# A change to a kernel

A Trainium2 kernel in raw Bass. Each change is traced through the code before it is run; then its result is given, and at the end why.

## The inputs

From the reference program:

~~~python
kernel_name = 'mk_adaln_d1_jaxref_r4_5d569c'
~~~

The reference program's inputs, by name, type and shape:

~~~text
L0_attn_x: float32 [4, 2048, 256]
L0_attn_head_dim_mask: int32 [128]
L0_attn_w_q: float32 [256, 128]
L0_attn_w_k: float32 [256, 128]
L0_attn_w_v: float32 [256, 128]
L0_attn_w_o: float32 [128, 256]
L0_ffn_shared_gate: float32 [512, 256]
L0_ffn_shared_up: float32 [512, 256]
L0_ffn_shared_down: float32 [256, 512]
L0_ffn_gate_w: float32 [8, 256, 512]
L0_ffn_up_w: float32 [8, 256, 512]
L0_ffn_down_w: float32 [8, 512, 256]
L0_ffn_router_w: float32 [8, 256]
L0_ffn_routing_bias: float32 [8]
L0_c: float32 [4, 256]
L0_wmod: float32 [256, 1536]
~~~

## The kernel

This version passes the check below. Parts that the changes do not touch are left out, as marked.

~~~python
from contextlib import ExitStack
import numpy as np
import concourse.bass as bass
from concourse import mybir
F32 = mybir.dt.float32
F32R = mybir.dt.float32r
BF16 = mybir.dt.bfloat16
I32 = mybir.dt.int32
U32 = mybir.dt.uint32
ALU = mybir.AluOpType
ACT = mybir.ActivationFunctionType
AX_X = mybir.AxisListType.X
P = 128
# ... lines 14 to 23 left out
def attention_phase(nc, d, x, cT_in, wmod, wqkv, wo, mask, router_w, router_bias):
    NB, S, H = x.shape
# ... lines 26 to 33 left out
    HALF = NT // 2
    RING = 3 * HALF
    QS = NG + 1
    with ExitStack() as ctx:
        sb = lambda n, s, t: ctx.enter_context(nc.sbuf_tensor(n, s, t))
        sem = lambda n: ctx.enter_context(nc.semaphore(n))
# ... lines 40 to 73 left out
        rstd = sb("rstd", [P, 3, 2], F32)
# ... lines 75 to 83 left out
        pT_hi = sb("pT_hi", [P, RING, GQ], F32R)
        pT_lo = sb("pT_lo", [P, RING, GQ], F32R)
# ... lines 86 to 141 left out
        def ring(G, k):
            return (NT * G + k) % RING
# ... lines 144 to 157 left out
        def _(sp):
# ... lines 159 to 167 left out
            def store_piece(i):
                sp.wait_ge(piece_split, 2 * i + 2)
                o = W * (i % 3)
                for part, src in enumerate((piece_hi[:].bitcast(F32), piece_raw[:])):
                    sp.dma_start(d.w_parts[i // 3, :, part, o:o + W], src).then_inc(piece_out, 16)
# ... lines 173 to 178 left out
            sp.dma_start(rows[:, :, :],
                         d.mod_d.rearrange("o (b n) -> o b n", b=NB)[:, :, 0:3 * H].to_broadcast([P, NB, 3 * H])
                         ).then_inc(rows_moved, 16)
            sp.dma_start(d.rw_raw[:], router_w).then_inc(d.router_loaded, 16)
            sp.dma_start(d.bias[:], router_bias.to_broadcast([P, d.E])).then_inc(d.router_loaded, 16)
# ... lines 184 to 210 left out
        def _(pool):
            d.set_constants(pool)
            def reciprocal_deviation(m):
                pool.wait_ge(stats_done, 4 * m + 4)
                pool.tensor_scalar(veps[:, m % 3, :], mv[:, m % 3, :, 1], EPS, None, ALU.add).then_inc(rstd_done, 1)
                pool.wait_ge(rstd_done, 2 * m + 1)
                pool.tensor_tensor(rstd[:, m % 3, :], veps[:, m % 3, :], d.minus_half[:, 0:2],
                                   ALU.pow).then_inc(rstd_done, 1)
            def normalise(m):
                pool.wait_ge(rstd_done, 2 * m + 2)
                for t in range(2):
                    pool.tensor_scalar(XS[:, m % 3, t, :], XS[:, m % 3, t, :], mv[:, m % 3, t, 0:1],
                                       rstd[:, m % 3, t:t + 1], ALU.subtract, ALU.mult).then_inc(xhat_done, 1)
# ... lines 224 to 257 left out
            pool.tensor_scalar(row_buf[:, 1, 0:H], row_buf[:, 1, 0:H], 1.0, None, ALU.add).then_inc(row_fix, 1)
# ... lines 259 to 288 left out
        def _(act):
            def turned(m):
# ... lines 291 to 293 left out
                for c in range(HC):
                    act.activation(vt[:, m % 2, GQ * c:GQ * c + GQ], x_home(m)[:, GQ * c:GQ * c + GQ], ACT.Identity,
                                   scale=mod_cols[:, 1, c, m // NG:m // NG + 1],
                                   bias=mod_cols[:, 0, c, m // NG:m // NG + 1]).then_inc(vt_done, 1)
# ... lines 298 to 304 left out
            def values_queries_high(m):
                act.wait_ge(vq_mm, m + 1)
                act.activation(v_of(m)[0], two_tiles(vq_home(m)[:, 0:GQ]), ACT.Copy).then_inc(vq_hi_done, 1)
                act.activation(q_of(m)[0], vq_home(m)[:, GQ:2 * GQ], ACT.Copy, scale=SCALE).then_inc(vq_hi_done, 1)
# ... lines 309 to 313 left out
            act.activation(ce[:], cT[:], ACT.Exp, scale=-1.0).then_inc(silu_c, 1)
# ... lines 315 to 331 left out
            def exps(G, c, h):
                t = 2 * G + c
                act.wait_ge(max_done, 4 * t + 4)
                act.activation(prob[:, c, PAIR * h:PAIR * h + PAIR], s_pair[h][:], ACT.Exp,
                               bias=negmax[:, c:c + 1], accum_out=esum[:, G % 2, c, h:h + 1]).then_inc(exp_done, 1)
# ... lines 337 to 536 left out
        def _(dve):
# ... lines 538 to 544 left out
            def normalise(m):
                dve.wait_ge(rstd_done, 2 * m + 2)
                for t in range(2):
                    dve.tensor_scalar(XS[:, m % 3, t, :], XS[:, m % 3, t, :], mv[:, m % 3, t, 0:1],
                                      rstd[:, m % 3, t:t + 1], ALU.subtract, ALU.mult).then_inc(xhat_done, 1)
# ... lines 550 to 568 left out
            dve.tensor_scalar(ce[:], ce[:], 1.0, None, ALU.add).then_inc(silu_c, 1)
# ... lines 570 to 578 left out
            dve.tensor_scalar(mod_cols[:, 1], cols[:, 1], 1.0, None, ALU.add).then_inc(mod_fix, 1)
# ... lines 580 to 618 left out
            def denominators(G):
                dve.wait_ge(exp_done, 4 * G + 4)
                dve.tensor_reduce(den[:, G % 2, :], esum[:, G % 2, :, :], AX_X, ALU.add).then_inc(den_done, 1)
# ... lines 622 to 626 left out
            def residual(G):
# ... lines 628 to 630 left out
                for c in range(2):
                    tile = XR[:, G % 3, c, :]
                    dve.scalar_tensor_tensor(out=tile, in0=y_bank[:, H * c:H * c + H],
                                             scalar=rden[:, G % 2, c:c + 1], in1=tile,
                                             op0=ALU.mult, op1=ALU.add).then_inc(x1_done, 1)
# ... lines 636 to 690 left out
def gated_blocks(ctx, nc, d, tag, count, H, I, streams=1):
    HC, IC = H // P, I // P
    f = Namespace()
    sb = lambda n, s, t: ctx.enter_context(nc.sbuf_tensor(f"{tag}_{n}", s, t))
    sem = lambda n: ctx.enter_context(nc.semaphore(f"{tag}_{n}"))
    f.bank = [ctx.enter_context(nc.psum_tensor(f"{tag}_bank{i}", [P, 512], F32)) for i in range(8)]
# ... lines 697 to 708 left out
    f.part = part = lambda t, m, par: t[:, par, 0:f.columns_at(m), :].rearrange("p c t -> p (c t)")
# ... lines 710 to 744 left out
    def act_rows_high(act, m, par):
        act.wait_ge(f.xT_mm, m + 1)
        act.activation(part(xT_hi, m, par), x_bank[:, 0:P * f.columns_at(m)], ACT.Copy).then_inc(f.xT_hi_done, 1)
# ... lines 748 to 753 left out
    def dve_rows_low(dve, m, par):
        dve.wait_ge(f.xT_hi_done, m + 1)
        dve.tensor_tensor(part(xT_lo, m, par), x_bank[:, 0:P * f.columns_at(m)], part(xT_hi, m, par).bitcast(F32),
# ... lines 757 to 769 left out
def join_statistics(dve, d, b):
# ... lines 771 to 773 left out
    gap, both, squares = d.mean_gap[:, tb], d.mean_sum[:, tb], d.squares[:, tb]
    dve.tensor_tensor(gap, mean(0), mean(1), ALU.subtract).then_inc(d.moments, 1)
    dve.tensor_tensor(both, mean(0), mean(1), ALU.add).then_inc(d.moments, 1)
    dve.tensor_tensor(squares, second(0), second(1), ALU.add).then_inc(d.moments, 1)
    dve.wait_ge(d.moments, 5 * b + 3)
    dve.scalar_tensor_tensor(out=gap, in0=gap, scalar=(d.row - 4) / 4.0, in1=gap,
                             op0=ALU.mult, op1=ALU.mult).then_inc(d.moments, 1)
    dve.wait_ge(d.moments, 5 * b + 4)
    dve.tensor_tensor(squares, squares, gap, ALU.add).then_inc(d.moments, 1)
def deviations(pool, d, b):
    tb = slice(d.TB * b, d.TB * b + d.TB)
    pool.wait_ge(d.moments, 5 * b + 5)
    pool.tensor_scalar(d.mean_gap[:, tb], d.squares[:, tb], 1.0 / (d.row - 4), EPS, ALU.mult, ALU.add
                       ).then_inc(d.rstd_done, 1)
    pool.wait_ge(d.rstd_done, 2 * b + 1)
    pool.tensor_tensor(d.rstd[:, tb], d.mean_gap[:, tb], d.minus_half[:], ALU.pow).then_inc(d.rstd_done, 1)
def offsets(dve, d, first, last):
    tb = slice(d.TB * first, d.TB * last + d.TB)
    dve.wait_ge(d.rstd_done, 2 * last + 2)
    dve.scalar_tensor_tensor(out=d.offset[:, tb], in0=d.mean_sum[:, tb], scalar=-0.5, in1=d.rstd[:, tb],
                             op0=ALU.mult, op1=ALU.mult).then_inc(d.offset_done, 1)
def keep_busy(pe, d, out, n):
    for _ in range(n):
        pe.matmul(out[:, 0:4 * P].rearrange("p (k n) -> p k n", k=4), d.before[:],
                  d.ones[:].unsqueeze(1).to_broadcast([P, 4, P]), start=True, stop=True)
def columns_of(parts, lo_at, o, n):
    return lambda c: parts[:, o + n * c:o + n * c + n], lambda c: parts[:, lo_at + o + n * c:lo_at + o + n * c + n]
def ffn_phase(nc, d, out):
    E, I, W, ROW = d.E, d.I, d.piece, d.row
    H = ROW - 4
    HC, IC = H // P, I // P
    NB, NT, TB = d.NB, d.NT, d.TB
    T = P * NT
    STEPS = d.steps
    ALL = STEPS + d.extra
    B = d.blocks
    NBLK = B - 1
    L0 = ALL + NBLK
    LATE = NT - ALL
    GROUPS = len(d.groups)
    GS = STEPS // GROUPS
    RING = d.ring
    C = 2
    CHUNKS = NT // C
    SLOTS = 8
    PIECE = I
    PIECES = 6 * W // PIECE
    Z, rows = d.Z, d.mod_rows
    with ExitStack() as ctx:
        sb = lambda n, s, t: ctx.enter_context(nc.sbuf_tensor(n, s, t))
        sem = lambda n: ctx.enter_context(nc.semaphore(n))
        f = gated_blocks(ctx, nc, d, "f", L0 + LATE, H, I, streams=2)
        f.columns_at = lambda m: 2 * HC if isinstance(m, int) and m < STEPS else HC
# ... lines 827 to 833 stand in the diff
        of_two = lambda ap: ap.rearrange("p (a n) -> p a n", a=2)
# ... lines 835 to 842 stand in the diff
        y, late_norm, late_vt = (of_two(more[:, o + 2 * H * k:o + 2 * H * k + 2 * H]) for k in range(3))
        assert o + 6 * H <= 2 * SLOT
        rstd, offset = d.rstd, d.offset
        ride = sb("ride", [P, 2, 4], F32)
        is_first = sb("is_first", [P, 2], F32)
        score = sb("score", [P, 2], F32)
# ... lines 849 to 855 stand in the diff
        best1, code1, best2, code2, total, gap, place2 = (
            sb(n, [P, GS, 2], F32) for n in ("best1", "code1", "best2", "code2", "total", "gap", "place2"))
        base = sb("base", [P, GROUPS + 1, E], F32)
        place_i = sb("place_i", [P, 2, NT], I32)
        count = sb("count", [P, E], F32)
        nblocks = sb("nblocks", [P, E], F32)
        ends = sb("ends", [P, E], F32)
        starts = sb("starts", [P, E + 1], F32)
        moved = sb("moved", [P, E + 1], F32)
        jump = sb("jump", [P, E], F32)
        PLAN_GROUP = GROUPS - 3
        behind = h_rows[PLAN_GROUP % RING].rearrange("p s t h -> p (s t h)")[:, 0:B * E].rearrange(
            "p (m e) -> p m e", e=E)
        over = behind[:, 0:d.most, :].rearrange("p m e -> p (m e)").rearrange("p (e m) -> p e m", e=E)
        moved_by = sb("moved_by", [P, B], F32)
        expert_of = sb("expert_of", [1, B + 2], F32)
        packed = sb("packed", [1, 3, B // 2], F32)
        free_i = sb("free_i", [1, E], I32)
        x_loaded, gate_loaded = d.x_loaded, sem("s_gate_loaded")
        router_split, offset_done = d.router_split, d.offset_done
        norm_done, scaled_done, rows_ready = sem("norm_done"), sem("scaled_done"), sem("rows_ready")
        single_done, vt_done = sem("single_done"), sem("f_vt_done")
        gy_done, biased_done = sem("gy_done"), sem("biased_done")
        logit_mm, logit_done, prob_done = sem("logit_mm"), sem("logit_done"), sem("prob_done")
        route, rank_mm, placed = sem("route"), sem("rank_mm"), sem("placed")
        sent = [sem(f"sent{i}") for i in range(RING)]
        free_known, padded, plan = sem("free_known"), sem("padded"), sem("plan")
        h_in = [sem("h_in0"), sem("h_in1")]
        y_sent = [sem("y_sent0"), sem("y_sent1")]
        y_copied, ride_done, told = sem("y_copied"), sem("ride_done"), sem("told")
        y_in = [sem(f"y_in{i}") for i in range(SLOTS)]
        y_sum = [sem(f"y_sum{i}") for i in range(SLOTS)]
        gated_done, out_done, stored = sem("gated"), sem("out_done"), sem("stored")
        block = ctx.enter_context(nc.Block())
        CHOSEN = 12
        SCORED = CHOSEN + 6
        ROUTE = SCORED + 6
        PLAN = 20 + E - 1
        ONCE = 16 * 2 * 2 * GS
        LOG_E = E.bit_length() - 1
        CLOSE = GROUPS - 2
        shared_weights = [columns_of(d.w_shared, 3 * W, W * k, n) for k, n in enumerate((I, I, H))]
        y_v = d.y_rows[0:2 * T, :].rearrange("(k t p) h -> k p t h", k=2, p=P)
        half = lambda j, par: j // 2 if isinstance(j, int) else (j - par) // 2
        def at(j):
            return slice(j, j + 1) if isinstance(j, int) else ds(j, 1)
        def steps(eng, step):
            for j in range(4):
                step(j, j % 2)
            with eng.Fori(2, NBLK // 2 - 1) as i:
                step(2 * i, 0)
                step(2 * i + 1, 1)
            for j in range(NBLK // 2 * 2 - 2, NBLK):
                step(j, j % 2)
        def both_halves(m, o):
            b = m // TB
            return rows[:, b:b + NB // 2 + 1:NB // 2, o:o + H]
        def rows_at(m):
            return h_rows[m // GS % RING][:, :, m % GS, 0:H]
# ... lines 915 to 923 stand in the diff
            return m if m < ALL else m - NBLK
        @block.sync
        def _(sp):
            sp.dma_start(rows[:, :, 0:H], d.mod_d.rearrange("o (b n) -> o b n", b=NB)[:, :, 3 * H:4 * H]
                         .to_broadcast([P, NB, H])).then_inc(gate_loaded, 16)
            for j in range(2):
                for k in range(HC):
                    src = d.mod_d.rearrange("o (b j c p) -> p (o j) c b", b=NB, j=4, c=HC)[:, j + 1, k, :]
                    sp.dma_start(d.mod_cols[:, j, k, :], src, allow_slow_non_contiguous=True).then_inc(gate_loaded, 16)
            for semaphore, value in d.x1_stored:
                sp.wait_ge(semaphore, value)
            for b in range(NB):
                if b not in d.first_half:
                    d.load_rows(sp, b)
            sp.wait_ge(d.s_const, d.n_tables)
            sp.dma_start(d.x_rows[d.spare_row:d.spare_row + P * E, :].rearrange("(e p) h -> p e h", p=P),
                         d.pad[:].unsqueeze(1).to_broadcast([P, E, ROW])).then_inc(padded, 16)
            sp.dma_start(d.w_all[:, 0, :].bitcast(F32), d.w_parts[1].rearrange("p a n -> p (a n)")
                         ).then_inc(d.w_ready, 16)
            sp.wait_ge(free_known, 1)
            for e in range(E):
                row = sp.value_load(free_i[0:1, e:e + 1], min_val=0, max_val=d.all_rows - P)
                sp.dma_start(d.x_rows[ds(row, P), :], d.pad[:]).then_inc(padded, 16)
            for b in range(NB):
                sp.wait_ge(x_loaded[b], 16)
            sp.wait_ge(gate_loaded, 80)
            sp.wait_ge(plan, PLAN)
            sp.wait_ge(f.xT_mm, ALL)
            sp.wait_ge(gy_done, ALL)
            for i in range(2):
                sp.wait_ge(sent[i], ONCE * (GROUPS // RING))
            sp.wait_ge(d.w_ready, 16)
            for e in range(1, E):
                if e >= 2:
                    end = sp.value_load(d.ends_i[0:1, e - 2:e - 1], min_val=0, max_val=NBLK)
                    hold(sp, d, f.y_mm, end + ALL)
                for k in range(PIECES):
                    part, o = k % 2, PIECE * (k // 2)
                    sp.dma_start(d.w_all[:, e % 2, 3 * W * part + o:3 * W * part + o + PIECE].bitcast(F32),
                                 d.w_parts[e + 1, :, part, o:o + PIECE]).then_inc(d.w_ready, 16)
                    sp.wait_ge(d.w_ready, 16 * (PIECES * (e - 1) + k + 2))
            def load(k):
                sp.dma_start(slots[:, k % SLOTS], y_v[0, :, C * k:C * k + C, :]).then_inc(y_in[k % SLOTS], 16)
            sp.wait_ge(f.y_mm, L0)
            for par in range(2):
                sp.wait_ge(y_sent[par], 16 * ((NBLK + 1 - par) // 2))
            for k in range(SLOTS):
                load(k)
            for k in range(CHUNKS):
                sp.wait_ge(out_done, k + 1)
                n = C * k
                sp.dma_start(out[n // TB, :, n % TB:n % TB + C, :], Z[:, d.home(n):d.home(n) + C, :]
                             ).then_inc(stored, 16)
                if k + SLOTS < CHUNKS:
                    load(k + SLOTS)
            sp.wait_ge(stored, 16 * CHUNKS)
        @block.gpsimd
        def _(pool):
            d.set_tables(pool)
            deviations(pool, d, NB - 1)
            for g, (first, size) in enumerate(d.groups):
                pool.wait_ge(rows_ready, first + size)
                pool.wait_ge(placed, 2 * g + 2)
                for i in range(size):
                    for part in range(2):
                        n = STEPS * part + first + i
                        for k in range(2):
                            pool.indirect_dma_start(
                                d.x_rows, bass.IndirectOffsetOnAxis(ap=place_i[:, k, n:n + 1], axis=0),
                                h_rows[g % RING][:, part, i, :], None).then_inc(sent[g % RING], 16)
            pool.wait_ge(padded, 16 * (E + 1))
            pool.wait_ge(plan, PLAN)
            for i in range(RING):
                pool.wait_ge(sent[i], ONCE * (GROUPS // RING))
            def load(j, par):
                row = pool.value_load(d.table[0:1, 0, at(j)], min_val=0, max_val=d.all_rows - P)
                pool.dma_start(h[:, par, :], d.x_rows[ds(row, P), :]).then_inc(h_in[par], 16)
            def scatter(j, par):
                if inside(j - 1, NBLK):
                    hold(pool, d, y_sent[1 - par], 16 * half(j - 1, 1 - par) + 16)
                hold(pool, d, y_copied, j + 1)
                pool.indirect_dma_start(d.y_rows, bass.IndirectOffsetOnAxis(ap=goes_to[:, par, :], axis=0),
                                        y[:, par, :], None).then_inc(y_sent[par], 16)
            def step(j, par):
                if inside(j + 2, NBLK):
                    pool.wait_ge(ride_done, j + 1)
                    hold(pool, d, f.xT_mm, j + ALL + 1)
                    load(j + 2, par)
                if inside(j - 2, NBLK):
                    scatter(j - 2, par)
            load(0, 0)
            load(1, 1)
            steps(pool, step)
            scatter(NBLK - 2, NBLK % 2)
            scatter(NBLK - 1, (NBLK - 1) % 2)
            for k in range(CHUNKS):
                pool.wait_ge(y_in[k % SLOTS], 16 * (k // SLOTS + 1))
                pool.dma_start(slots[:, k % SLOTS], y_v[1, :, C * k:C * k + C, :], accum_op=ALU.add
                               ).then_inc(y_sum[k % SLOTS], 16)
        @block.scalar
        def _(act):
            def normalise(m):
                if m % TB == 0:
# ... lines 1027 to 1042 stand in the diff
                               bias=offset[:, n:n + 1]).then_inc(single_done, 1)
            def single_high(s):
                m = step_of(s)
                b = (STEPS + s) // TB
# ... lines 1047 to 1055 stand in the diff
                                   scale=d.mod_cols[:, 1, c, b:b + 1], bias=d.mod_cols[:, 0, c, b:b + 1]
                                   ).then_inc(vt_done, 1)
                act.wait_ge(vt_done, HC * s + HC)
                act.activation(f.part(f.xT_hi, m, m % 2), single_vt(s), ACT.Copy).then_inc(f.xT_hi_done, 1)
            normalise(0)
            normalise(1)
            f.act_rows_high(act, 0, 0)
            for n in range(ALL):
                if n + 2 < STEPS:
                    normalise(n + 2)
                elif n + 2 < ALL:
                    normalise_single(n + 2 - STEPS)
                if n >= 1:
                    f.act_products_high(act, n - 1, (n - 1) % 2)
                if STEPS <= n + 1 < ALL:
                    single_high(n + 1 - STEPS)
                else:
# ... lines 1073 to 1079 stand in the diff
                act.wait_ge(told, 3 * j + 3)
                if inside(j - 2, NBLK):
                    hold(act, d, y_sent[par], 16 * half(j, par))
                act.activation(y[:, par, :], f.y_bank[par][:, 0:H], ACT.Copy, scale=score[:, par:par + 1]
                               ).then_inc(y_copied, 1)
            def step(j, par):
                if isinstance(j, int) and j >= NBLK - 2:
                    normalise_single(d.extra + j - (NBLK - 2))
                if inside(j - 2, NBLK):
                    output(j - 2, par)
                f.act_products_high(act, j + (ALL - 1), 1 - par)
                if inside(j + 1, NBLK):
                    f.act_rows_high(act, j + (ALL + 1), 1 - par)
                else:
                    single_high(d.extra)
                f.act_silu(act, j + ALL, par)
            steps(act, step)
            for i in range(LATE):
                s = d.extra + i
                if i + 2 < LATE:
                    normalise_single(s + 2)
                if i < 2:
                    output(NBLK - 2 + i, (NBLK + i) % 2)
                f.act_products_high(act, L0 + i - 1, (L0 + i - 1) % 2)
                if i + 1 < LATE:
                    single_high(s + 1)
                f.act_silu(act, L0 + i, (L0 + i) % 2)
            f.act_products_high(act, L0 + LATE - 1, (L0 + LATE - 1) % 2)
        @block.tensor
        def _(pe):
# ... lines 1110 to 1116 stand in the diff
                    mm = pe.matmul(l_bank[:, o:o + 2 * E], x, rw_both[:, c, :], start=(c == 0), stop=(c == HC - 1))
                    if part == 1 and c == HC - 1:
                        mm.then_inc(logit_mm, 1)
                order = [(0, False)] + [(c, True) for c in range(HC)] + [(c, False) for c in range(1, HC)]
                return iter([lambda part=part, c=c, low=low: small(part, c, low)
                             for part in range(2) for c, low in order])
            def ranks(g):
                size = d.groups[g][1]
                pe.wait_ge(route, ROUTE * g + CHOSEN)
                picks = chosen_bf[:, :, :, :].rearrange("p t s e -> p (t s e)")
                wide = 2 * size * E
                pe.matmul(r_bank[:, 0:wide], d.before[:], picks, start=True, stop=False)
                for s in range(1, 2 * size):
                    pe.matmul(r_bank[:, E * s:wide], d.ones[:], picks[:, 0:wide - E * s], start=False,
                              stop=s == 2 * size - 1)
                for t in range(2 * size):
                    mm = pe.matmul(r_bank[:, wide:wide + E], d.ones[:], picks[:, E * t:E * t + E],
                                   start=(t == 0), stop=(t == 2 * size - 1))
                mm.then_inc(rank_mm, 1)
            def turn(m):
                par = m % 2
                if m < STEPS:
                    ap = rows_at(m)
                    f.pe_turn_rows(pe, m, par, lambda c: ap[:, c // HC, P * (c % HC):P * (c % HC) + P],
                                   rows_ready, m + 1)
                else:
                    s = tile_of(m) - STEPS
                    f.pe_turn_rows(pe, m, par, lambda c: single_norm(s)[:, P * c:P * c + P], single_done, s + 1)
            def turn_block(j, par):
                f.pe_turn_rows(pe, j + ALL, par, lambda c: h[:, par, P * c:P * c + P], h_in[par],
                               16 * half(j, par) + 16)
            def down(m, par, weights):
                if not isinstance(m, int) or ALL <= m - 2 < L0:
                    f.pe_down(pe, m, par, weights, y_copied, m - (ALL + 1))
                elif m >= 2:
                    f.pe_down(pe, m, par, weights, f.y_out, shared_count(m - 2))
                else:
                    f.pe_down(pe, m, par, weights)
            keep_busy(pe, d, r_bank, 10)
            turn(0)
            keep_busy(pe, d, r_bank, 4)
            pe.wait_ge(router_split, 2)
            pe.wait_ge(d.shared_ready, 16)
            for n in range(ALL):
                if n >= 2:
                    down(n - 2, n % 2, shared_weights)
                if n >= 1:
                    f.pe_turn_products(pe, n - 1, (n - 1) % 2)
                if n + 1 < ALL:
# ... lines 1166 to 1173 stand in the diff
                if n % GS == 0 and n // GS > CLOSE and n <= STEPS:
                    ranks(n // GS - 1)
            pe.wait_ge(plan, PLAN)
            def weights_of(e):
                def columns(o, n):
                    return lambda c: d.w_all[:, ds(e & 1, 1), o + n * c:o + n * c + n]
                return [(columns(W * k, n), columns(3 * W + W * k, n)) for k, n in enumerate((I, I, H))]
            def experts(i):
                packed = pe.value_load(d.table[0:1, 1, at(i)], min_val=0, max_val=E ** 4 - 1)
                return [(packed >> (LOG_E * k)) & (E - 1) for k in range(4)]
            who = []
            def step(j, par):
                if par == 0:
                    who[:] = experts(j // 2 if isinstance(j, int) else half(j, 0))
                e = who[2 + par]
                down(j + (ALL - 2), par, weights_of(who[par]) if inside(j - 2, NBLK) else shared_weights)
                f.pe_turn_products(pe, j + (ALL - 1), 1 - par)
                if inside(j + 1, NBLK):
                    turn_block(j + 1, 1 - par)
                else:
                    turn(L0)
                pe.wait_ge(d.w_ready, 16 * PIECES * e + 16)
                f.pe_gate_up(pe, j + ALL, par, weights_of(e))
            steps(pe, step)
            for i in range(LATE):
                m = L0 + i
                down(m - 2, m % 2, weights_of(who[1 + i]) if i < 2 else shared_weights)
                f.pe_turn_products(pe, m - 1, (m - 1) % 2)
                if i + 1 < LATE:
                    turn(m + 1)
                f.pe_gate_up(pe, m, m % 2, shared_weights)
            last = L0 + LATE - 1
            down(last - 1, (last - 1) % 2, shared_weights)
            f.pe_turn_products(pe, last, last % 2)
            down(last, last % 2, shared_weights)
        @block.vector
# ... lines 1210 to 1238 stand in the diff
                    dve.wait_ge(gate_loaded, 80)
                dve.tensor_tensor(gys[m >= L0][:, m % 2, :], f.y_bank[m % 2][:, 0:H], rows[:, tile_of(m) // TB, 0:H],
                                  ALU.mult).then_inc(f.y_out, 1)
            def shared_out(m):
                dve.wait_ge(f.y_out, shared_count(m))
                z = Z[:, d.home(tile_of(m)), :]
                dve.tensor_tensor(z, gys[m >= L0][:, m % 2, :], z, ALU.add).then_inc(gy_done, 1)
            def in_group(t, first, size):
                return t.rearrange("p (s t) -> p t s", s=2)[:, first:first + size]
            def riding(g, j):
                return h_rows[g % RING][:, :, :, H + j].rearrange("p s t -> p t s")
            three_d = lambda v: v[:, :, :, :].rearrange("p t s e -> p (t s) e")
            two_d = lambda v: v[:, :, :].rearrange("p t s -> p (t s)")
            wide = lambda v: two_d(v).unsqueeze(2).to_broadcast([P, 2 * GS, E])
            codes = d.codes[:].unsqueeze(1).to_broadcast([P, 2 * GS, E])
            r = [0]
            def routed(ins):
                ins.then_inc(route, 1)
                r[0] += 1
                dve.wait_ge(route, r[0])
            def choose_first(g):
                if g == 0:
                    dve.wait_ge(d.s_const, d.n_tables)
                dve.wait_ge(prob_done, g + 1)
                routed(dve.tensor_reduce(two_d(best1), three_d(probs), AX_X, ALU.max))
                routed(dve.tensor_tensor(three_d(same), three_d(probs), wide(best1), ALU.is_equal))
                routed(dve.tensor_tensor(three_d(coded), three_d(same), codes, ALU.mult))
                routed(dve.tensor_reduce(two_d(code1), three_d(coded), AX_X, ALU.max))
                routed(dve.tensor_tensor(three_d(pick1), three_d(coded), wide(code1), ALU.is_equal))
                routed(dve.scalar_tensor_tensor(out=three_d(rest), in0=three_d(pick1), scalar=-4.0,
                                                in1=three_d(probs), op0=ALU.mult, op1=ALU.add))
            def choose_second(g):
                routed(dve.tensor_reduce(two_d(best2), three_d(rest), AX_X, ALU.max))
                routed(dve.tensor_tensor(three_d(same), three_d(rest), wide(best2), ALU.is_equal))
                routed(dve.tensor_tensor(three_d(coded), three_d(same), codes, ALU.mult))
                routed(dve.tensor_reduce(two_d(code2), three_d(coded), AX_X, ALU.max))
                routed(dve.tensor_tensor(three_d(pick2), three_d(coded), wide(code2), ALU.is_equal))
                routed(dve.tensor_tensor(three_d(chosen_bf), three_d(pick1), three_d(pick2), ALU.add))
                assert r[0] == ROUTE * g + CHOSEN
            def scores(g):
                first, size = d.groups[g]
                routed(dve.tensor_tensor(two_d(total), two_d(best1), two_d(best2), ALU.add))
                routed(dve.reciprocal(two_d(total), two_d(total)))
                routed(dve.tensor_tensor(two_d(gap), two_d(best1), two_d(best2), ALU.subtract))
                routed(dve.tensor_copy(riding(g, 0), in_group(d.tokens[:], first, size)))
                routed(dve.tensor_tensor(riding(g, 2), best2[:], total[:], ALU.mult))
                routed(dve.tensor_tensor(riding(g, 3), gap[:], total[:], ALU.mult))
                assert r[0] == ROUTE * g + SCORED
            def place(g):
# ... lines 1288 to 1290 left out
                routed(dve.tensor_tensor(three_d(slot), r_bank[:, 0:cols].rearrange("p (t e) -> p t e", e=E),
                                         base[:, g, :].unsqueeze(1).to_broadcast([P, 2 * size, E]), ALU.add))
                routed(dve.tensor_tensor(base[:, g + 1, :], r_bank[:, cols:cols + E], base[:, g, :], ALU.add))
                for k, (pick, to) in enumerate(((pick1, riding(g, 1)), (pick2, place2[:]))):
                    routed(dve.tensor_tensor(three_d(coded), three_d(slot), three_d(pick), ALU.mult))
                    routed(dve.tensor_reduce(to, coded[:], AX_X, ALU.add))
                    dve.tensor_copy(in_group(place_i[:, k, :], first, size), to).then_inc(placed, 1)
                assert r[0] == ROUTE * (g + 1)
            def routing(n):
                g, i = n // GS - 1, n % GS
# ... lines 1301 to 1314 left out
            def plan_ends():
                dve.wait_ge(sent[PLAN_GROUP % RING], ONCE * (PLAN_GROUP // RING + 1))
                op(dve.tensor_tensor(count[:], base[:, GROUPS, :], d.first_row[:, 0:E], ALU.subtract))
                op(dve.tensor_tensor(over, count[:].unsqueeze(2).to_broadcast([P, E, d.most]),
                                     c.limits[:].unsqueeze(1).to_broadcast([P, E, d.most]), ALU.is_gt))
                op(dve.tensor_reduce(nblocks[:], over, AX_X, ALU.add))
                op(dve.tensor_copy(ends[:], nblocks[:]))
                for e in range(1, E):
                    op(dve.tensor_tensor(ends[:, e:e + 1], ends[:, e - 1:e], nblocks[:, e:e + 1], ALU.add))
            def plan_experts():
                op(dve.memset(starts[:, 0:1], 0.0))
                op(dve.tensor_copy(starts[:, 1:E + 1], ends[:]))
                op(dve.scalar_tensor_tensor(out=moved[:], in0=starts[:], scalar=-float(P), in1=d.first_row[:, 0:E + 1],
                                            op0=ALU.mult, op1=ALU.add))
                op(dve.tensor_tensor(jump[:], moved[:, 1:E + 1], moved[:, 0:E], ALU.subtract))
                op(dve.tensor_tensor(behind, c.numbers[:].unsqueeze(2).to_broadcast([P, B, E]),
                                     ends[:].unsqueeze(1).to_broadcast([P, B, E]), ALU.is_ge))
                op(dve.memset(expert_of[:, 0:2], 0.0))
                op(dve.tensor_reduce(expert_of[:, 2:], behind[0:1, :, 0:E - 1], AX_X, ALU.add))
# ... lines 1334 to 1337 left out
                for k in (2, 1, 0):
                    op(dve.scalar_tensor_tensor(out=packed[:, k], in0=so_far, scalar=float(E), in1=digit[k],
                                                op0=ALU.mult, op1=ALU.add))
                    so_far = packed[:, k]
                op(dve.tensor_copy(d.table[:, 1, 0:B // 2], packed[:, 0]))
            def plan_rows():
                op(dve.tensor_tensor(behind, behind, jump[:].unsqueeze(1).to_broadcast([P, B, E]), ALU.mult))
                op(dve.tensor_reduce(moved_by[:], behind, AX_X, ALU.add))
                op(dve.tensor_tensor(d.block_rows[:], c.own_rows[:], moved_by[:], ALU.add))
# ... lines 1347 to 1354 left out
            def tell(j, par):
                dve.wait_ge(ride_done, j + 1)
                if inside(j - 2, NBLK):
                    hold(dve, d, y_sent[par], 16 * half(j, par))
                dve.tensor_tensor(is_first[:, par:par + 1], ride[:, par, 1:2], d.block_rows[:, at(j)],
                                  ALU.is_equal).then_inc(told, 1)
                dve.wait_ge(told, 3 * j + 1)
                dve.scalar_tensor_tensor(out=goes_to[:, par, :], in0=is_first[:, par:par + 1], scalar=-float(T),
                                         in1=ride[:, par, 0:1], op0=ALU.mult, op1=ALU.add).then_inc(told, 1)
                dve.scalar_tensor_tensor(out=score[:, par:par + 1], in0=is_first[:, par:par + 1],
                                         scalar=ride[:, par, 3:4], in1=ride[:, par, 2:3],
                                         op0=ALU.mult, op1=ALU.add).then_inc(told, 1)
            def gate_chunk(k):
                dve.wait_ge(y_sum[k % SLOTS], 16 * (k // SLOTS + 1))
                gate = rows[:, C * k // TB, 0:H].unsqueeze(1).to_broadcast([P, C, H])
                dve.tensor_tensor(slots[:, k % SLOTS], slots[:, k % SLOTS], gate, ALU.mult).then_inc(gated_done, 1)
            def output_chunk(k):
                own = Z[:, d.home(C * k):d.home(C * k) + C, :]
                dve.wait_ge(gy_done, max(ALL, C * k + C))
                dve.wait_ge(gated_done, k + 1)
                dve.tensor_tensor(own, own, slots[:, k % SLOTS], ALU.add).then_inc(out_done, 1)
            dve.tensor_copy(base[:, 0, :], d.first_row[:, 0:E]).then_inc(d.base_set, 1)
            scale(0)
            shift(0)
            scale(1)
            shift(1)
            f.dve_rows_low(dve, 0, 0)
            join_statistics(dve, d, NB - 1)
            for n in range(ALL):
                if n == 2:
                    offsets(dve, d, NB - 1, NB - 1)
                if n + 2 < STEPS:
                    scale(n + 2)
                if n >= 2:
                    gated(n - 2)
                if n + 2 < STEPS:
                    shift(n + 2)
                if n >= 2:
                    shared_out(n - 2)
                if n >= 1:
                    f.dve_products_low(dve, n - 1, (n - 1) % 2)
                if STEPS <= n + 1 < ALL:
                    single_low(n + 1 - STEPS)
                elif n + 1 < STEPS:
                    f.dve_rows_low(dve, n + 1, (n + 1) % 2)
                else:
                    rides(0, 0)
                    f.dve_rows_low(dve, ALL, 0)
                routing(n)
# ... lines 1404 to 1411 stand in the diff
                    plan_experts()
                if n == STEPS + 4:
                    plan_rows()
            def step(j, par):
                if not inside(j - 2, NBLK):
                    gated(j + ALL - 2)
                f.dve_products_low(dve, j + (ALL - 1), 1 - par)
                if inside(j + 1, NBLK):
                    f.dve_rows_low(dve, j + (ALL + 1), 1 - par)
                else:
                    single_low(d.extra)
                if not inside(j - 2, NBLK):
                    shared_out(j + ALL - 2)
                f.dve_products(dve, j + ALL, par)
                if inside(j - 1, NBLK):
                    tell(j - 1, 1 - par)
                if inside(j + 1, NBLK):
                    rides(j + 1, 1 - par)
            steps(dve, step)
            tell(NBLK - 1, (NBLK - 1) % 2)
            chunk = 0
            for i in range(LATE):
                m = L0 + i
                if i >= 2:
                    gated(m - 2)
                f.dve_products_low(dve, m - 1, (m - 1) % 2)
                if i + 1 < LATE:
                    single_low(d.extra + i + 1)
                if i >= 2:
                    shared_out(m - 2)
                f.dve_products(dve, m, m % 2)
                while chunk < CHUNKS - 1 and 2 * (chunk + 1) <= 3 * (i - 2):
                    gate_chunk(chunk)
                    output_chunk(chunk)
                    chunk += 1
            f.dve_products_low(dve, L0 + LATE - 1, (L0 + LATE - 1) % 2)
            gate_chunk(chunk)
            for m in (L0 + LATE - 2, L0 + LATE - 1):
                gated(m)
                shared_out(m)
            output_chunk(chunk)
            assert chunk == CHUNKS - 1
def constants(nc, d, sb, sem, E, NBLK):
    d.ident = sb("ident", [P, P], F32)
    d.minus_half = sb("minus_half", [P, 16], F32)
    d.before = sb("before", [P, P], BF16)
    d.ones = sb("ones", [P, P], BF16)
    d.codes = sb("codes", [P, E], F32)
# ... lines 1460 to 1481 left out
        H = d.row - 4
# ... lines 1483 to 1495 left out
def layer(nc, x, mask, cT_in, wmod, wqkv, wo, shared_gate, shared_up, shared_down, router_w, router_bias,
          gate_w, up_w, down_w, out):
    d = Namespace()
    NB, S, H = x.shape
    E = router_w.shape[2]
    T = NB * S
    TOP = 2
    d.NB, d.NT, d.E = NB, T // P, E
# ... lines 1504 to 1508 left out
    I = shared_gate.shape[2]
# ... lines 1510 to 1514 left out
    d.extra = 8
# ... lines 1516 to 1526 left out
    with ExitStack() as ctx:
        sb = lambda n, s, t: ctx.enter_context(nc.sbuf_tensor(n, s, t))
        sem = lambda n: ctx.enter_context(nc.semaphore(n))
        d.mod_rows = sb("mod_rows", [P, NB, 3 * H], F32)
        d.stats1 = sb("stats1", [P, T // P, 6], F32)
        d.mean_gap, d.mean_sum, d.squares, d.rstd, d.offset = (
# ... lines 1533 to 1543 left out
        d.bias = sb("bias", [P, E], F32)
# ... lines 1545 to 1550 left out
        d.Z = nc.alloc_sbuf_tensor_at("Z", [P, T // P, H], F32, offset=d.z_at)
# ... lines 1552 to 1554 left out
        d.home = lambda n: d.TB * batches.index(n // d.TB) + n % d.TB
        def load_rows(sp, b):
            t = d.home(d.TB * b)
            sp.dma_start(d.Z[:, t:t + d.TB, :], d.x1[S * b:S * b + S, :].rearrange("(t p) h -> p t h", p=P)
# ... lines 1559 to 1570 left out
        d.I = I
# ... lines 1572 to 1577 left out
    H = a["wmod"].shape[0]
    E, _, I = a["ffn_gate_w"].shape
# ... lines 1580 to 1606 left out
~~~

## The check

Each version is built for the chip and then run in the instruction-level simulator with its race detector on. The run must end, and the outputs must be finite and agree with the reference within bounds. A version can fail by a data race, a semaphore race, a deadlock, NaN or inf, wrong values, a read of memory that it has not written, or a refusal by the build. The simulator fills memory that was never written with NaN and refuses most reads of bytes that still belong to an earlier tile.

## Change 1, to the kernel above

~~~diff
--- before.py
+++ after.py
@@ -827,7 +827,6 @@
         x_bank, l_bank, r_bank = f.bank[3], f.bank[6], f.bank[7]
         rw_both, bias = d.rw_both, d.bias
         rw_hi = rw_both[:, :, 0:E]
-        biased = sb("biased", [P, 2, E], F32)
         spare = d.w_all[:, 1, :].bitcast(F32)
         SLOT = 2 * GS * ROW
         in_slot = lambda ap: ap.rearrange("p (s t h) -> p s t h", s=2, t=GS)
@@ -835,8 +834,8 @@
         more = sb("more_rows", [P, 2 * SLOT], F32)
         h_rows = [in_slot(part[:, SLOT * i:SLOT * i + SLOT]) for part in (spare, more) for i in range(2)]
         o = SLOT * 2
-        norm = spare[:, o:o + 4 * H].rearrange("p (a s h) -> p a s h", a=2, s=2)
-        scaled = sb("scaled", [P, 2, 2, H], F32)
+        early_norm = of_two(spare[:, o:o + 2 * H])
+        early_vt = sb("early_vt", [P, 2, H], F32)
         gys = [of_two(spare[:, o + 4 * H:o + 6 * H]), of_two(more[:, 0:2 * H])]
         h = of_two(more[:, SLOT:SLOT + 2 * ROW])
         o = SLOT + 2 * ROW
@@ -849,7 +848,7 @@
         goes_to = sb("goes_to", [P, 2, 1], I32)
         slots = d.w_all[:, 0, 0:SLOTS * C * H].bitcast(F32).rearrange("p (r t h) -> p r t h", r=SLOTS, t=C)
         three = lambda n, t=F32: sb(n, [P, GS, 2, E], t)
-        logits, probs = three("logits"), three("probs")
+        biased, logits, probs = three("biased"), three("logits"), three("probs")
         same, coded, pick1, rest, pick2 = (three(n) for n in ("same", "coded", "pick1", "rest", "pick2"))
         chosen_bf = three("chosen_bf", BF16)
         slot = three("slot")
@@ -915,9 +914,9 @@
         def step_of(s):
             return STEPS + s if s < d.extra else L0 + s - d.extra
         def single_norm(s):
-            return norm[:, s % 2, 0, :] if s < d.extra else late_norm[:, s % 2, :]
+            return early_norm[:, s % 2, :] if s < d.extra else late_norm[:, s % 2, :]
         def single_vt(s):
-            return scaled[:, s % 2, 0, :] if s < d.extra else late_vt[:, s % 2, :]
+            return early_vt[:, s % 2, :] if s < d.extra else late_vt[:, s % 2, :]
         def shared_count(m):
             return m + 1 if m < ALL else ALL + m - L0 + 1
         def tile_of(m):
@@ -1027,16 +1026,15 @@
                     act.wait_ge(offset_done, m // TB + 1)
                     for k in (m // TB, m // TB + NB // 2):
                         act.wait_ge(x_loaded[k], 16)
-                if m >= 2:
-                    act.wait_ge(scaled_done, m - 1)
+                g = m // GS
+                if m % GS == 0 and g >= RING:
+                    act.wait_ge(sent[g % RING], ONCE * (g // RING))
                 for part in range(2):
                     n = m + STEPS * part
-                    act.activation(norm[:, m % 2, part, :], Z[:, d.home(n), :], ACT.Identity, scale=rstd[:, n:n + 1],
+                    act.activation(rows_at(m)[:, part, :], Z[:, d.home(n), :], ACT.Identity, scale=rstd[:, n:n + 1],
                                    bias=offset[:, n:n + 1]).then_inc(norm_done, 1)
             def normalise_single(s):
-                if s < 2:
-                    act.wait_ge(scaled_done, STEPS - 1 + s)
-                else:
+                if s >= 2:
                     act.wait_ge(f.xT_mm, step_of(s - 2) + 1)
                 n = STEPS + s
                 act.activation(single_norm(s), Z[:, d.home(n), :], ACT.Identity, scale=rstd[:, n:n + 1],
@@ -1047,9 +1045,7 @@
                 act.wait_ge(f.xT_mm, m + 1)
                 if s == 0:
                     act.wait_ge(gate_loaded, 80)
-                if s < 2:
-                    act.wait_ge(rows_ready, STEPS)
-                else:
+                if s >= 2:
                     act.wait_ge(f.xT_lo_done, step_of(s - 2) + 1)
                 for c in range(HC):
                     act.activation(single_vt(s)[:, P * c:P * c + P], x_bank[:, P * c:P * c + P], ACT.Identity,
@@ -1073,7 +1069,7 @@
                     f.act_rows_high(act, n + 1, (n + 1) % 2)
                 f.act_silu(act, n, n % 2)
                 if n < STEPS and n % GS == GS - 1:
-                    act.wait_ge(logit_done, n + 1)
+                    act.wait_ge(logit_done, n // GS + 1)
                     act.activation(probs[:], logits[:], ACT.Sigmoid).then_inc(prob_done, 1)
             def output(j, par):
                 act.wait_ge(f.y_mm, j + ALL + 1)
@@ -1110,7 +1106,7 @@
             def router(n):
                 def small(part, c, low):
                     x = (f.xT_lo if low else f.xT_hi)[:, n % 2, HC * part + c, :]
-                    o = 2 * E * part
+                    o = 4 * E * (n % GS) + 2 * E * part
                     if low:
                         pe.matmul(l_bank[:, o:o + E], x, rw_hi[:, c, :], start=False, stop=False)
                         return
@@ -1166,8 +1162,8 @@
                     turn(n + 1)
                 else:
                     turn_block(0, 0)
-                if 1 <= n < STEPS:
-                    pe.wait_ge(logit_done, n)
+                if 1 <= n < STEPS and n % GS == 0:
+                    pe.wait_ge(logit_done, n // GS)
                 f.pe_gate_up(pe, n, n % 2, shared_weights, router(n) if n < STEPS else iter(()))
                 if n < STEPS and n % GS == 1 and 0 < n // GS <= CLOSE:
                     ranks(n // GS - 1)
@@ -1210,29 +1206,27 @@
         def _(dve):
             def scale(m):
                 dve.wait_ge(norm_done, 2 * m + 2)
-                dve.tensor_tensor(scaled[:, m % 2, :, :], norm[:, m % 2, :, :], both_halves(m, 2 * H),
+                dve.tensor_tensor(rows_at(m), rows_at(m), both_halves(m, 2 * H),
                                   ALU.mult).then_inc(scaled_done, 1)
             def shift(m):
                 dve.wait_ge(scaled_done, m + 1)
-                g = m // GS
-                if m % GS == 0 and g >= RING:
-                    dve.wait_ge(sent[g % RING], ONCE * (g // RING))
-                dve.tensor_tensor(rows_at(m), scaled[:, m % 2, :, :], both_halves(m, H),
+                dve.tensor_tensor(rows_at(m), rows_at(m), both_halves(m, H),
                                   ALU.add).then_inc(rows_ready, 1)
             def single_low(s):
                 m = step_of(s)
                 dve.wait_ge(f.xT_hi_done, m + 1)
                 dve.tensor_tensor(f.part(f.xT_lo, m, m % 2), single_vt(s), f.part(f.xT_hi, m, m % 2).bitcast(F32),
                                   ALU.subtract).then_inc(f.xT_lo_done, 1)
-            def add_logits(n):
-                if n == 0:
+            def add_logits(g):
+                if g == 0:
                     dve.wait_ge(d.router_loaded, 32)
-                dve.wait_ge(logit_mm, n + 1)
-                parts = l_bank[:, 0:4 * E].rearrange("p (s k e) -> p s k e", s=2, k=2)
-                dve.tensor_tensor(biased[:], parts[:, :, 0, :], bias[:].unsqueeze(1).to_broadcast([P, 2, E]),
+                dve.wait_ge(logit_mm, GS * (g + 1))
+                parts = l_bank[:, 0:4 * E * GS].rearrange("p (q k e) -> p q k e", k=2, e=E)
+                by_tile = lambda v: v[:, :, :, :].rearrange("p t s e -> p (t s) e")
+                dve.tensor_tensor(by_tile(biased), parts[:, :, 0, :], bias[:].unsqueeze(1).to_broadcast([P, 2 * GS, E]),
                                   ALU.add).then_inc(biased_done, 1)
-                dve.wait_ge(biased_done, n + 1)
-                dve.tensor_tensor(logits[:, n % GS], parts[:, :, 1, :], biased[:], ALU.add).then_inc(logit_done, 1)
+                dve.wait_ge(biased_done, g + 1)
+                dve.tensor_tensor(by_tile(logits), parts[:, :, 1, :], by_tile(biased), ALU.add).then_inc(logit_done, 1)
             def gated(m):
                 dve.wait_ge(f.y_mm, m + 1)
                 if m == 0:
@@ -1404,8 +1398,8 @@
                 if n == STEPS + 1:
                     dve.tensor_copy(free_i[:], base[0:1, GROUPS, :]).then_inc(free_known, 1)
                 f.dve_products(dve, n, n % 2)
-                if n < STEPS:
-                    add_logits(n)
+                if n < STEPS and n % GS == GS - 1:
+                    add_logits(n // GS)
                 if n == STEPS + 2:
                     plan_ends()
                 if n == STEPS + 3:
~~~

### Trace

1. The hunks, in order.
 - `biased` [P,2,E] goes; it returns as `three("biased")`, [P,GS,2,E].
 - `norm` (4H floats in `spare` at 2*SLOT) becomes `early_norm` (2H there); `scaled` [P,2,2,H] becomes `early_vt` [P,2,H].
 - `single_norm` and `single_vt` point at these.
 - ACT `normalise` writes `rows_at(m)` and takes the `sent` wait; its `scaled_done` wait goes.
 - `normalise_single` and `single_high` lose their s<2 waits.
 - `logit_done` counts groups; the router columns in `l_bank` gain `4 * E * (n % GS)`; the PE waits once per group.
 - DVE `scale` and `shift` work in place; `add_logits` runs once per group.

2. Names and space. `of_two` sits between `in_slot` and `more`, before `early_norm` uses it. `early_norm` covers 2*SLOT to 2*SLOT+2H; `gys[0]` starts at 2*SLOT+4H, and `h_rows[0..1]` end at 2*SLOT. Nothing overlaps. `scaled` shrinks by 2H floats, while `biased` grows by 2E(GS-1) floats. The assert `o + 6 * H <= 2 * SLOT`, with o = SLOT+2*ROW and ROW = H+4, gives 8H+8 <= 2*GS*(H+4), so GS is at least 4. With GS=4 the growth is 6E floats, small against 2H. No new space problem is visible.

3. Does ACT overwrite ring rows still being sent? For m=0, g=0 and no wait is needed. At the first m of group g=RING, ACT waits `sent[0] >= ONCE`. ONCE = 64*GS is GS tiles times two parts times two destinations times 16, the full total for group 0. No later group's sends on that semaphore can be issued yet, because the pool waits for the new group's `rows_ready`, which depends on this ACT write. So the threshold has only one meaning. The later tiles of the group follow in ACT order, and the last group uses the same arithmetic.

4. DVE lost its own `sent` wait. Are its writes to the rows and riding columns still ordered? `scale(m)` waits `norm_done >= 2*m+2`, and those increments come from activations after ACT's wait. `shift` and later `scores` follow on DVE. The order passes through ACT. The riding columns H..H+3 are outside `rows_at`, which stops at H.

5. Old PE reads of the same ring rows: `turn(m)` transposes them, and ACT has waited `f.xT_mm` for the old tile in `act_rows_high` before reaching the new group. That closes the write-after-read against PE. Old DVE writes precede `rows_ready`, hence the transposes and the sends.

6. In-place arithmetic. For m=0, ACT raises `norm_done` to 2, `scale(0)` reads both parts and raises `scaled_done` to 1, and `shift(0)` waits 1. For m=5 the values are 12 and 6; for m=STEPS-1 they are 2*STEPS and STEPS. Each tensor_tensor has identical source and destination patterns, so no partial overlap arises. The Trainium skill's VectorE page says DRAIN does not make same-engine read-after-write safe; the `scaled_done` wait supplies that order. PE reads only after `rows_ready >= m+1`. The values remain norm*scale+shift.

7. Could the moved wait deadlock? ACT stops at n = GS*g-2, before its products for n-1. DVE used to stop in `shift(n + 2)` of that same iteration, so placement of group g-RING had to come from iterations through n-1. Those need silu(n-1), rows-high(n) and products-high(n-2), all issued earlier by ACT. PE iteration n-1 likewise needs nothing from ACT after its stop. The pool's `rows_ready` and `placed` thresholds for that old group can therefore be met. No cycle closes.

8. Single tiles. s=0 and s=1 now write unused `early_norm` slots and `early_vt` slots, so the old protections for shared `norm` and `scaled` have no object. At s=2, `normalise_single` waits `xT_mm` of s=0, and `single_high` waits `xT_lo_done` of s=0; the last early s=7 waits on s=5. The load of expert 1 into `w_all[:,1]` waits `xT_mm >= ALL`, `gy_done >= ALL` and both spare ring sends, which covers these bytes.
 For the late tiles, removing ACT's `rows_ready` wait raises a question about `late_norm` over `h_rows[3]`. ACT first passes `xT_mm` for expert blocks; their h loads follow the pool's waits on every ring send, and the transposes follow `rows_ready`. Those bytes are free.

9. Router bank. With GS=4, n%GS=0 uses 0..4E-1, n%GS=1 uses 4E..8E-1, n%GS=3 ends at 16E. The passing `experts` packing uses E**4; for E=8 the total is 128 columns, inside 512. Even 32 experts would still fit at GS=4.
 Does `start=(c == 0)` spoil an earlier tile? The PSUM page of the Trainium skill says a first matmul clears bits, not data, over the bank and quadrants. The iterator finishes part 0 before part 1, and tile n before n+1; no accumulation remains open across a start. Low matmuls reach o..o+E-1 while its own high bits are set, so they add. Earlier columns keep their finished sums.

10. Bank access order. `logit_mm` grows once per tile. DVE waits GS for g=0, 2*GS for g=1, and STEPS for the last group, so PE has finished the group. PE's first write of group 1, at n=GS, waits `logit_done >= 1`, raised by the second PSUM read. In between, PE alone writes. The waits removed at n=1..GS-1 protected reads that no longer occur. ACT at n=GS-1 waits 1, and at n=2*GS-1 waits 2. DVE reaches `add_logits` after `dve_products(n)`, which needs silu(n), issued before ACT's wait.

11. Shapes. The column is 4E*t+2E*s+E*k+e; `(q k e)` gives q=2t+s, matching `(t s)` in `by_tile`. Bias broadcasts to [P,2*GS,E]. Each DVE operation has one PSUM input, fp32 and SBUF output. `biased_done >= g+1` separates the write and read of `biased`. The next logits writes occur later than before, at the group end, after `routing` has consumed the old group; the inner routing lines are left out, but this write is only moved later. The ACT sigmoid still writes `probs` after the final logit increment of the group.

12. Forecast weighing. No deadlock, bank conflict or lost value follows from the printed lines. The riskiest new access is ACT's direct activation into a ring row still subject to indirect sends; `act.wait_ge(sent[g % RING], ONCE * (g // RING))` closes it, with `norm_done` carrying the order to DVE. Unprinted helpers and aliases leave limited uncertainty. The version is expected to pass.

Verdict before the run: it passes the check (chance of passing: 87 in 100).

### Result

The version passed the check. It also gave the right result on a Trainium2 chip.

## Why change 1 passed

A near version failed with a data race:

~~~text
PsumBankConflict: PSUM bank conflict (core 0): PE WRITE(f_bank6) and the earlier DVE READ(f_bank6) both use PSUM bank 6, partitions 0-31, and nothing orders them: the earlier instruction is DVE instruction #985 and engine PE is only synchronized with DVE instructions through #983.
Prior Instruction I-15418 : DVE TensorTensor wait:S[biased_done]>=1 out=[dt.float32@logits_set:[[64, 128], [1, 64]]] in=[dt.float32@f_bank6_set+8:[[512, 128], [16, 8], [1, 8]], dt.float32@biased_set:[[64, 128], [1, 64]]] op=AluOpType.add  update:S[logit_done]++1
[cut]
~~~

From that version to this one:

~~~diff
--- before.py
+++ after.py
@@ -1107,5 +1107,5 @@
                 def small(part, c, low):
                     x = (f.xT_lo if low else f.xT_hi)[:, n % 2, HC * part + c, :]
-                    o = 4 * E * (n % (2 * GS)) + 2 * E * part
+                    o = 4 * E * (n % GS) + 2 * E * part
                     if low:
                         pe.matmul(l_bank[:, o:o + E], x, rw_hi[:, c, :], start=False, stop=False)
@@ -1163,6 +1163,6 @@
                 else:
                     turn_block(0, 0)
-                if 2 * GS <= n < STEPS and n % GS == 0:
-                    pe.wait_ge(logit_done, n // GS - 1)
+                if 1 <= n < STEPS and n % GS == 0:
+                    pe.wait_ge(logit_done, n // GS)
                 f.pe_gate_up(pe, n, n % 2, shared_weights, router(n) if n < STEPS else iter(()))
                 if n < STEPS and n % GS == 1 and 0 < n // GS <= CLOSE:
@@ -1222,6 +1222,5 @@
                     dve.wait_ge(d.router_loaded, 32)
                 dve.wait_ge(logit_mm, GS * (g + 1))
-                o = 4 * E * GS * (g % 2)
-                parts = l_bank[:, o:o + 4 * E * GS].rearrange("p (q k e) -> p q k e", k=2, e=E)
+                parts = l_bank[:, 0:4 * E * GS].rearrange("p (q k e) -> p q k e", k=2, e=E)
                 by_tile = lambda v: v[:, :, :, :].rearrange("p t s e -> p (t s) e")
                 dve.tensor_tensor(by_tile(biased), parts[:, :, 0, :], bias[:].unsqueeze(1).to_broadcast([P, 2 * GS, E]),
~~~

The easiest place to break was the router's PSUM bank. DVE reads `l_bank` twice per group in `add_logits`, and PE then writes the next group's columns there. The passing version orders them with `if 1 <= n < STEPS and n % GS == 0: pe.wait_ge(logit_done, n // GS)`. The second read raises `logit_done`, so at n=4 PE waits for 1.

The message's `[16, 8], [1, 8]` gives E=8 and 2*GS=8, so GS=4 and one group fills 16*8 = 128 columns.

The near version alternated two 128-column halves, `4 * E * (n % (2 * GS))`, and began waiting only at `2 * GS <= n` with `n // GS - 1`. The blamed read carries `wait:S[biased_done]>=1` and starts at `f_bank6_set+8`, so it is group 0's second read. PE was synchronized only through DVE #983, while the read is #985. The PE write is likely group 1's in the other half; its instruction is cut.

Separate columns did not help. The message names bank 6, partitions 0-31, and the PSUM skill page states the rule: guard by bank × quadrant, not address. The sent waits moved to ACT hold by the printed code; no run shows them removed.

The trace in hindsight. The forecast was right. Step 10 decided it: it set PE's first group 1 write at n=GS against `logit_done >= 1`, after both DVE reads of the bank, which is exactly the order the near version lacked. Step 9's "for E=8" agrees with the printed input shapes, while GS=4 was an assumption; the message's shapes confirm both, and 128 columns follow. Step 10's claim about `dve_products(n)` needing silu(n) and step 11's about `routing` rested on left-out helper lines. The pass, on simulator and chip, settles the doubt about unprinted helpers and aliases for this run. Step 3's `sent` reasoning stands on the printed waits, and a version without them was not run.

To carry over. When per-tile PSUM handshakes are merged into per-group ones, check that the producer's first write of the next group waits for the consumer's last read anywhere in the same bank and quadrant, even if the columns are disjoint.
